# A change to a kernel

A Trainium2 kernel in Tile for eight cores. Each change is traced through the code before it is run; then its result is given, and at the end why.

## The inputs

From the reference program:

~~~python
kernel_name = 'mk_macaron_d1_jaxref_r8_0ca6c4'
~~~

The reference program's inputs, by name, type and shape, before any split over the cores:

~~~text
L0_attn_x: bfloat16 [8, 512, 128]
L0_attn_Wq: bfloat16 [128, 128]
L0_attn_bq: bfloat16 [128]
L0_attn_Wk: bfloat16 [128, 128]
L0_attn_bk: bfloat16 [128]
L0_attn_Wv: bfloat16 [128, 128]
L0_attn_bv: bfloat16 [128]
L0_attn_gamma: bfloat16 [128]
L0_attn_beta: bfloat16 [128]
L0_ffn_ln_gamma: bfloat16 [128]
L0_ffn_ln_beta: bfloat16 [128]
L0_ffn_router_w: bfloat16 [8, 128]
L0_ffn_gate_up_w: bfloat16 [8, 768, 128]
L0_ffn_down_w: bfloat16 [8, 128, 384]
L0_ffn_shared_gate_up_w: bfloat16 [256, 128]
L0_ffn_shared_down_w: bfloat16 [128, 128]
~~~

## The kernel

This version passes the check below.

~~~python
import contextlib
import heapq
import concourse.bass as bass
from concourse import mybir
from concourse import masks
F32 = mybir.dt.float32
BF = mybir.dt.bfloat16
ACTF = mybir.ActivationFunctionType
OP = mybir.AluOpType
AX = mybir.AxisListType
EPS = 1e-5
E = 8
NT = 4
RS = float(1.0 / 128.0 ** 0.5)
TB = ((-244450, 61950, -157950, -383650), (28700, -157550, -156450, -300800), (20050, -188900, -117800, -317100), (29650, 342000, -37250, 41200), (-185750, -186900, 14700, -37700), (360300, -23450, 257450, 25950), (-248400, -103400, -36350, -168500))
NU = {(1, 0): 0, (1, 1): 0, (1, 2): 0, (1, 3): 0, (2, 0): 0, (2, 1): 0, (2, 2): 0, (2, 3): 0}
CAPS = {'acc': 2, 'g': 2, 'misc': 4, 'u': 4}
PICK = {"('x1', 3)": 'DVE', "('xo', 0)": 'DVE', "('xo', 1)": 'DVE', 'eTa2': 'DVE', 'sca2': 'DVE', 'ys0f2t0': 'DVE', 'ys0f2t3': 'DVE', 'ys1f1t1': 'DVE', 'ys1f2t0': 'DVE', 'zTa0': 'DVE'}
EXPG = 1
OFF = {(1, 0, 1), (1, 0, 5), (1, 2, 3), (2, 0, 5), (2, 1, 2), (2, 1, 3), (2, 3, 5)}
RG1 = [(0, 1), (2, 3)]
RG2 = [(0, 1), (2, 3)]
EM1 = 0.36787944117144233
def input_shard_spec():
    return {"L0_attn_x": (("core_a", "core_b", "hbm"), None, None)}
LAT = {"PE": 190, "ACT": 140, "DVE": 130, "POOL": 110, "DMA": 0}
TICK, PHASE, WARM = 3413.0, 1874.0, 3060
class Psum:
    def __init__(self, cls, shape, dtype, name):
        self.cls, self.shape, self.dtype, self.name = cls, shape, dtype, name
        self.left = 0
        self.bank = None
        self.tile = None
    def __getitem__(self, k):
        return self.tile[k]
class Accum:
    def __init__(self, T, n):
        self.T, self.n, self.i = T, n, 0
    def mm(self, out, lhsT, rhs):
        self.T.matmul(out, lhsT=lhsT, rhs=rhs, start=self.i == 0, stop=self.i == self.n - 1, skip_group_check=True)
        self.i += 1
class Task:
    pass
class Sched:
    def __init__(self, classes):
        self.tasks = []
        self.writer, self.readers = {}, {}
        self.classes = classes
        self.tile = 0
        self.stage = 0
        self.seen = {}
    def at(self, stage, tile):
        self.stage, self.tile = stage, tile
    def op(self, eng, cost, fn, r=(), w=(), ps=(), at=0, bias=0, lat=None, tab=None):
        t = Task()
        k0 = (list(w) or [None])[0]
        k0 = k0[0] if isinstance(k0, tuple) and not isinstance(k0[0], str) else k0
        t.name = getattr(k0, 'name', None) or (k0.a[2] if hasattr(k0, 'a') else str(k0))
        t.opts = dict(zip(eng, cost)) if isinstance(eng, tuple) else {eng: cost}
        t.alts = dict(t.opts)
        if len(t.opts) > 1:
            t.name += str(self.seen.setdefault(t.name, 0)) if self.seen.get(t.name) else ""
            self.seen[t.name] = self.seen.get(t.name, 0) + 1
            e = PICK.get(t.name, eng[0])
            t.opts = {e: t.opts[e]}
        t.eng = None
        t.tab = tab
        t.fn, t.psum, t.ready, t.bias, t.lat = fn, tuple(ps), at, bias, lat
        t.idx = len(self.tasks)
        t.grp = (self.stage, self.tile)
        t.succ, t.end = [], None
        deps = set()
        for k in r:
            if k in self.writer:
                deps.add(self.writer[k])
            self.readers.setdefault(k, []).append(t)
        for k in w:
            if k in self.writer:
                deps.add(self.writer[k])
            deps.update(x for x in self.readers.get(k, ()) if x is not t)
            self.writer[k] = t
            self.readers[k] = []
        for p in t.psum:
            p.left += 1
        t.nd = len(deps)
        for d in deps:
            d.succ.append(t)
        self.tasks.append(t)
        return t
    def order(self):
        for t in reversed(self.tasks):
            c = min(t.opts.values())
            if "PE" in t.opts:
                c = c / 1.95
            l = t.lat if t.lat is not None else max(LAT[e] for e in t.opts)
            t.prio = c + t.bias + max((s.prio + l for s in t.succ), default=0)
        for t in self.tasks:
            t.prio += TB[t.grp[0]][t.grp[1]]
        free_at = {e: 0.0 for e in LAT}
        pool = list(range(8))
        used = dict.fromkeys(self.classes, 0)
        pend = {e: [] for e in LAT}
        ticks = {}
        table = ["silu"]
        def clock(now):
            k = int((now + PHASE) // TICK)
            if ticks.get(k - 1, 0) < WARM:
                return 1.2
            return 2.4 if ticks.get(k - 2, 0) < WARM else 1.95
        def cost(t, e, now):
            if e == "PE":
                return t.opts[e] / clock(now) + 3
            return t.opts[e] + (1283 if t.tab and t.tab != table[0] else 0)
        for t in self.tasks:
            if t.nd == 0:
                for e in t.opts:
                    pend[e].append(t)
        events = [0.0]
        out = []
        releases = []
        now = 0.0
        left = len(self.tasks)
        busy = dict.fromkeys(LAT, 0.0)
        while left:
            while releases and releases[0][0] <= now:
                _, _, p = heapq.heappop(releases)
                pool.append(p.bank)
                used[p.cls] -= 1
            progress = True
            while progress:
                progress = False
                for e in LAT:
                    while free_at[e] <= now:
                        best = None
                        for t in pend[e]:
                            if t.ready > now:
                                continue
                            need = [p for p in t.psum if p.bank is None]
                            if need and (not pool or used[need[0].cls] >= self.classes[need[0].cls]):
                                continue
                            if any(max(now, free_at[o]) + t.opts[o] < now + t.opts[e] for o in t.opts if o != e):
                                continue
                            if best is None or (t.prio, -t.idx) > (best.prio, -best.idx):
                                best = t
                        if best is None:
                            break
                        t = best
                        for o in t.opts:
                            pend[o].remove(t)
                        progress = True
                        t.eng = e
                        for p in t.psum:
                            if p.bank is None:
                                p.bank = pool.pop(0)
                                used[p.cls] += 1
                        c = cost(t, e, now)
                        table[0] = t.tab or table[0]
                        if e == "PE":
                            k = int((now + PHASE) // TICK)
                            ticks[k] = ticks.get(k, 0) + t.opts[e]
                        busy[e] += c
                        t.end = now + c
                        lt = LAT[e] if t.lat is None else t.lat
                        free_at[e] = t.end
                        heapq.heappush(events, t.end)
                        out.append((now, t.idx, t))
                        left -= 1
                        for p in t.psum:
                            p.left -= 1
                            if p.left == 0:
                                heapq.heappush(releases, (t.end + lt, id(p), p))
                                heapq.heappush(events, t.end + lt)
                        for s in t.succ:
                            s.nd -= 1
                            lat = lt if not (e == "PE" and "PE" in s.opts) else 0
                            s.ready = max(s.ready, t.end + lat)
                            heapq.heappush(events, s.ready)
                            if s.nd == 0:
                                for o in s.opts:
                                    pend[o].append(s)
            nxt = None
            while events:
                v = heapq.heappop(events)
                if v > now:
                    nxt = v
                    break
            if nxt is None:
                if not left:
                    break
                nxt = min([t.ready for e in LAT for t in pend[e] if t.ready > now], default=None)
                assert nxt is not None, "schedule stuck"
            now = nxt
        out.sort(key=lambda z: (z[0], z[1]))
        self.end = max(t.end for t in self.tasks)
        self.busy = busy
        self.ticks = ticks
        return out
def c_pe(n):
    return n
def c_act(n, ptr=0):
    return 52 + n / 1.2 + 93 * ptr
def c_dve(n, rate=0.96, ptr=0):
    return 69 + n / rate + 60 * ptr
def c_pool(n):
    return 50 + n * 2.07
def c_dve2(n):
    return 69 + n / 1.92
def kernel(tc, ins, outs):
    nc = tc.nc
    V, S, P, T = nc.vector, nc.scalar, nc.gpsimd, nc.tensor
    ENG = {"DVE": V, "POOL": P}
    x = ins["L0_attn_x"]
    stack = contextlib.ExitStack()
    with stack:
        cp = stack.enter_context(tc.tile_pool(name="const", bufs=1))
        wp = stack.enter_context(tc.tile_pool(name="work", bufs=1))
        pp = stack.enter_context(tc.tile_pool(name="psum", bufs=1, space=bass.MemoryType.PSUM))
        stack.enter_context(tc.manual_schedule())
        class Lazy:
            def __init__(self, shape, dtype, name, tag=None):
                self.a = (shape, dtype, name, tag)
                self.t = None
            def __getitem__(self, k):
                if self.t is None:
                    sh, dt, nm, tg = self.a
                    self.t = wp.tile(sh, dt, name=nm, tag=tg or nm)
                return self.t[k]
        dummy = cp.tile([128, 512], BF, name="dummy")
        V.memset(dummy[:], 0.0)
        xb = cp.tile([128, NT, 128], BF, name="xb")
        xv = x[0].rearrange("(a p) d -> p a d", p=128)
        nc.sync.dma_start(out=xb[:, 0:1, :], in_=xv[:, 0:1, :])
        nc.sync.dma_start(out=xb[:, 1:NT, :], in_=xv[:, 1:NT, :])
        ident = cp.tile([128, 128], BF, name="ident")
        masks.make_identity(nc, ident[:])
        mhalf = cp.tile([128, NT], F32, name="mhalf")
        P.memset(mhalf[:], -0.5)
        grow = cp.tile([1, 2, 128], BF, name="grow")
        cols = cp.tile([128, 2], F32, name="cols")
        for i, nm in enumerate(("L0_ffn_ln_gamma", "L0_ffn_ln_beta")):
            nc.scalar.dma_start(out=grow[:, i, :], in_=ins[nm][:].unsqueeze(0))
        rw = cp.tile([8, 128], BF, name="rw")
        nc.scalar.dma_start(out=rw[:], in_=ins["L0_ffn_router_w"][:, :])
        junk = cp.tile([128, 2], F32, name="junk")
        S.activation(junk[:, 0:1], dummy[:, 0:1], ACTF.Silu)
        guT = cp.tile([128, E, 768], BF, name="guT")
        sguT = cp.tile([128, 256], BF, name="sguT")
        dT = cp.tile([128, 3, E, 128], BF, name="dT")
        sdT = cp.tile([128, 128], BF, name="sdT")
        wqT = cp.tile([128, 128], BF, name="wqT")
        wkT = cp.tile([128, 128], BF, name="wkT")
        wvT = cp.tile([128, 128], BF, name="wvT")
        def tr(o, i):
            nc.sync.dma_start_transpose(out=o, in_=i)
        gu, dw = ins["L0_ffn_gate_up_w"], ins["L0_ffn_down_w"]
        for a, b in ((0, 2), (2, 5), (5, 8)):
            tr(guT[:, a:b, :].rearrange("p e f -> p (e f)"), gu[a:b].rearrange("e f d -> (e f) d"))
            tr(dT[:, :, a:b, :].rearrange("p j e d -> p j (e d)"), dw[a:b].rearrange("e d f -> (e d) f"))
        tr(sguT[:], ins["L0_ffn_shared_gate_up_w"][:, :])
        tr(sdT[:], ins["L0_ffn_shared_down_w"][:, :])
        tr(wqT[:], ins["L0_attn_Wq"][:, :])
        tr(wkT[:], ins["L0_attn_Wk"][:, :])
        tr(wvT[:], ins["L0_attn_Wv"][:, :])
        brow = cp.tile([128, 3, 128], BF, name="brow")
        P.memset(brow[:], 0.0)
        for i, nm in enumerate(("L0_attn_bq", "L0_attn_bk", "L0_attn_bv")):
            nc.sync.dma_start(out=brow[0:1, i, :], in_=ins[nm][:].unsqueeze(0))
        ag = cp.tile([128, 128], BF, name="ag")
        ab = cp.tile([128, 128], BF, name="ab")
        nc.sync.dma_start(out=ag[:], in_=ins["L0_attn_gamma"][:].partition_broadcast(128))
        nc.sync.dma_start(out=ab[:], in_=ins["L0_attn_beta"][:].partition_broadcast(128))
        identh = cp.tile([128, 128], BF, name="identh")
        one2 = cp.tile([128, 2], F32, name="one2")
        V.memset(one2[:, 0:1], -1.0)
        V.memset(one2[:, 1:2], 1.0)
        ones = cp.tile([128, 128], BF, name="ones")
        V.memset(ones[:], 1.0)
        lng, lnb = cols[:, 0:1], cols[:, 1:2]
        rwT = cp.tile([128, 8], BF, name="rwT")
        x1 = cp.tile([128, NT, 128], F32, name="x1")
        x2 = cp.tile([128, NT, 128], BF, name="x2")
        xo = cp.tile([128, NT, 128], BF, name="xo")
        every = [cp.tile([64, 8, 256], BF, name=f"every{t}") for t in range(NT)]
        sc_ = Sched(CAPS)
        op = sc_.op
        warm = Psum("misc", [128, 512], F32, "warm")
        def do_warm(n):
            T.matmul(warm[:, 0:n], lhsT=dummy[:, 0:128], rhs=dummy[:, 0:n], start=True, stop=True)
        for i in range(4):
            op("PE", 512, lambda: do_warm(512), ps=[warm], w=["warm"], at=500)
        for i in range(14):
            op("PE", 128, lambda: do_warm(128), ps=[warm], w=["warm"], at=500, bias=-200000)
        col_ps = Psum("misc", [128, 2], F32, "col_ps")
        def mm_col():
            for i in range(2):
                T.matmul(col_ps[:, i:i + 1], lhsT=grow[:, i, :], rhs=ones[0:1, 0:1], start=True, stop=True)
        op("PE", 16, mm_col, ps=[col_ps], w=[col_ps], at=3350)
        op("DVE", 80, lambda: V.tensor_copy(cols[:], col_ps[:, :]), ps=[col_ps], r=[col_ps], w=["lnc"])
        rwT_ps = Psum("misc", [128, 8], BF, "rwT_ps")
        op("PE", 8, lambda: T.transpose(rwT_ps[:, :], rw[:], ident[0:8, 0:8]), ps=[rwT_ps], w=[rwT_ps], at=5000)
        op("DVE", 80, lambda: V.tensor_copy(rwT[:], rwT_ps[:, :]), ps=[rwT_ps], r=[rwT_ps], w=["rwT"])
        op("DVE", 110, lambda: V.tensor_scalar(identh[:], ident[:], 0.5, None, OP.mult), w=["identh"], at=1500)
        op("DMA", 0, None, w=["sgu"], at=13800)
        op("DMA", 0, None, w=["sd0"], at=14850)
        op("DVE", 110, lambda: V.tensor_scalar(sdT[:], sdT[:], 0.5, None, OP.mult), r=["sd0"], w=["sd"])
        for e in range(E):
            op("DMA", 0, None, w=[("gu", e)], at=4950 if e < 2 else 8400 if e < 5 else 12000)
            op("DMA", 0, None, w=[("d", e)], at=5900 if e < 2 else 9700 if e < 5 else 13300)
        op("DMA", 0, None, w=["wqkv"], at=21000)
        for t in range(NT):
            op("DMA", 0, None, w=[("xb", t)], at=2150 if t == 0 else 3270)
        def evac(n, dst, src, r, w, ps):
            def fn():
                if t.eng == "ACT":
                    S.copy(dst(), src())
                else:
                    V.tensor_copy(dst(), src())
            t = op(("ACT", "DVE"), (c_act(n), c_dve(n)), fn, r=r, w=w, ps=ps)
        def rstd(src, key, tag, double, ps=()):
            mv = Lazy([128, 2], F32, "mv" + tag)
            rs = Lazy([128, 1], F32, "rs" + tag)
            st = Lazy([128, 6], F32, "st" + tag)
            op("DVE", 202, lambda: V.bn_stats(st[:, :], src()), r=key if isinstance(key, list) else [key], w=[st], ps=ps)
            op("DVE", 75, lambda: V.bn_aggr(mv[:, :], st[:, :]), r=[st], w=[mv])
            c0, c1 = (1.0 + EPS, EPS * EPS) if double else (1.0, EPS)
            op("POOL", 151, lambda: P.tensor_scalar(rs[:, :], mv[:, 1:2], c0, c1, OP.mult, OP.add), r=[mv], w=[rs])
            op("POOL", 505, lambda: P.tensor_tensor(rs[:, :], rs[:, :], mhalf[:, 0:1], OP.pow), r=[rs], w=[rs])
            return mv, rs
        def normed(dst, src, skey, mv, rs):
            def f():
                V.tensor_scalar(dst[:, :], src(), mv[:, 0:1], rs[:, :], OP.subtract, OP.mult)
            op("DVE", 240, f, r=[skey, rs, mv], w=[dst])
        def ffn_pre(t, src, skey, f):
            tag = f"f{f}t{t}"
            sv = lambda: src[:, t, :]
            mv, rs = rstd(sv, skey, tag, True)
            xn = Lazy([128, 128], BF, "xn" + tag)
            normed(xn, sv, skey, mv, rs)
            nT_ps = Psum("misc", [128, 128], BF, "nTps" + tag)
            op("PE", 128, lambda: T.transpose(nT_ps[:, :], xn[:, :], ident[:]), r=[xn], w=[nT_ps], ps=[nT_ps])
            nT = Lazy([128, 128], BF, "nT" + tag)
            op("ACT", c_act(128, 2), lambda: S.activation(nT[:, :], nT_ps[:, :], ACTF.Identity, bias=lnb, scale=lng),
               r=[nT_ps, "lnc"], w=[nT], ps=[nT_ps])
            return nT
        def router(tiles, nTs, f):
            n = len(tiles)
            tag = f"f{f}r{tiles[0]}"
            lg = Psum("misc", [128, n, 8], F32, "lg" + tag)
            def mm_l():
                for i, nT in enumerate(nTs):
                    T.matmul(lg[:, i, :], lhsT=nT[:, :], rhs=rwT[:], start=True, stop=True)
            op("PE", 8 * n + 40, mm_l, r=nTs + ["rwT"], w=[(lg, i) for i in range(n)], ps=[lg])
            lk = [(lg, i) for i in range(n)]
            sm = lambda nm, k=8: Lazy([128, n, k], F32, nm + tag)
            M8, D, msk, top, R, a_, b_, e_ = (sm(q) for q in ("M8", "D", "msk", "top", "R", "ea", "eb", "ex"))
            Z, Z1, th = sm("Z", 1), sm("Z1", 1), sm("th", 1)
            comb = Lazy([128, n, 8], BF, "comb" + tag)
            c8 = 69 + 8 * n / 0.96
            def bc(a):
                return a.to_broadcast([128, n, 8])
            for i in range(n):
                op("DVE", 73, lambda i=i: V.max(M8[:, i, :], lg[:, i, :]), r=[(lg, i)], w=[(M8, i)], ps=[lg])
            mk = [(M8, i) for i in range(n)]
            op("DVE", c8, lambda: V.tensor_tensor(D[:, :, :], M8[:, :, :], bc(M8[:, :, 0:1]), OP.subtract), r=mk, w=[D])
            op("DVE", c8, lambda: V.tensor_tensor(msk[:, :, :], lg[:, :, :], bc(M8[:, :, 1:2]), OP.is_ge), r=lk + mk, w=[msk], ps=[lg])
            op("DVE", c8, lambda: V.tensor_tensor(top[:, :, :], lg[:, :, :], bc(M8[:, :, 0:1]), OP.is_ge), r=lk + mk, w=[top], ps=[lg])
            op("DVE", c8, lambda: V.scalar_tensor_tensor(R[:, :, :], msk[:, :, :], 0.5, top[:, :, :], OP.mult, OP.subtract), r=[msk, top], w=[R])
            op("ACT", 190, lambda: S.activation(a_[:, :, :], D[:, :, :], ACTF.Silu, bias=one2[:, 0:1]), r=[D], w=[a_], tab="silu")
            op("ACT", 190, lambda: S.activation(b_[:, :, :], D[:, :, :], ACTF.Silu, bias=one2[:, 1:2], scale=-1.0), r=[D], w=[b_], tab="silu")
            op("DVE", 69 + 50 * n, lambda: V.reciprocal(b_[:, :, :], b_[:, :, :]), r=[b_], w=[b_])
            op("DVE", c8, lambda: V.scalar_tensor_tensor(e_[:, :, :], a_[:, :, :], -1.0, b_[:, :, :], OP.mult, OP.mult), r=[a_, b_], w=[e_])
            op("DVE", c8, lambda: V.tensor_reduce(Z[:, :, 0], e_[:, :, :], AX.X, OP.add), r=[e_], w=[Z])
            op("DVE", 85, lambda: V.reciprocal(Z1[:, :, :], Z[:, :, :]), r=[Z], w=[Z1])
            op("DVE", 72, lambda: V.scalar_tensor_tensor(Z[:, :, :], e_[:, :, 1:2], EM1, Z1[:, :, :], OP.subtract, OP.mult), r=[e_, Z1], w=[Z])
            op("ACT", 96, lambda: S.activation(th[:, :, :], Z[:, :, :], ACTF.Tanh, scale=0.5), r=[Z], w=[th], tab="silu")
            op("DVE", c8, lambda: V.tensor_tensor(R[:, :, :], R[:, :, :], bc(th[:, :, :]), OP.mult), r=[R, th], w=[R])
            op("DVE", c8, lambda: V.scalar_tensor_tensor(comb[:, :, :], msk[:, :, :], 0.5, R[:, :, :], OP.mult, OP.add), r=[msk, R], w=[comb])
            return comb
        def ffn(t, src, skey, dkey, f, nT, comb, ci):
            tag = f"f{f}t{t}"
            nq = 2 - NU.get((f, t), 1)
            fac = Lazy([128, E, 128], BF, "fac" + tag, f"fac{t}")
            if nq < 2:
                cT_ps = Psum("misc", [8, 128], F32, "cTps" + tag)
                op("PE", 128, lambda: T.matmul(cT_ps[:, :], lhsT=comb[:, ci, :], rhs=identh[:], start=True, stop=True), r=[comb, "identh"], w=[cT_ps], ps=[cT_ps])
                cT = Lazy([8, 128], BF, "cT" + tag)
                evac(128, lambda: cT[:, :], lambda: cT_ps[:, :], [cT_ps], [cT], [cT_ps])
                cd = nc.dram_tensor("cd" + tag, [8, 128], BF)
                cbs = Lazy([128, E, 128], BF, "cbs" + tag, f"cbs{t}")
                op("DMA", 380, lambda: nc.sync.dma_start(out=cd[:, :], in_=cT[:, :]), r=[cT], w=["cd" + tag], lat=1900)
                op("DMA", 380, lambda: nc.sync.dma_start(out=cbs[:, 4 * nq:, :], in_=cd[4 * nq:, :].partition_broadcast(128)),
                   r=["cd" + tag], w=[cbs], lat=2100 + 360 * (2 - nq))
            yp = [Psum("acc", [128, 4, 128], F32, f"yp{q}" + tag) for q in range(nq)]
            ys = [Lazy([128, 4, 128], BF, f"ys{q}" + tag, f"ys{q}t{t}") for q in range(nq)]
            for q in range(2):
                if q >= nq:
                    fo = op(("POOL", "DVE"), (1000, 340), None, r=[cbs, nT], w=[(fac, q)])
                    fo.fn = lambda fo=fo, q=q: ENG[fo.eng].tensor_tensor(
                        fac[:, q * 4:q * 4 + 4, :], cbs[:, q * 4:q * 4 + 4, :], nT[:, :].unsqueeze(1).to_broadcast([128, 4, 128]), OP.mult)
                else:
                    op("POOL", 1000, lambda q=q: P.tensor_tensor(
                        fac[:, q * 4:q * 4 + 4, :], identh[:].unsqueeze(1).to_broadcast([128, 4, 128]),
                        comb[:, ci, q * 4:q * 4 + 4].unsqueeze(2).to_broadcast([128, 4, 128]), OP.mult), r=[comb, "identh"], w=[(fac, q)])
            acc = Psum("acc" if nq < 2 else "misc", [128, 128], F32, "acc" + tag)
            blocks = [(-1, 0)] + [(e, j) for e in range(E) for j in range(3)]
            grps = [blocks[0:1]] + [blocks[i:i + 4] for i in range(1, 25, 4)]
            aa = Accum(T, 2 + 4 * nq + 12 * (2 - nq))
            ay = [Accum(T, 12) for q in range(nq)]
            akeys = []
            ylast = [(yp[nq - 1], g) for g in range(3 * nq - 2, 3 * nq + 1)] if nq else []
            def acc_op(cols, fn, r):
                akeys.append((acc, len(akeys)))
                op("PE", cols, fn, r=list(r) + ylast, w=[akeys[-1]], ps=[acc])
            def mm_f(q):
                for e in range(4 * q, 4 * q + 4):
                    aa.mm(acc[:, :], fac[:, e, :], ys[q][:, e % 4, :])
            for gi, grp in enumerate(grps):
                k = len(grp)
                gp = Psum("g", [128, 4, 128], F32, f"gp{gi}" + tag)
                up = Psum("u", [128, 4, 128], F32, f"up{gi}" + tag)
                s = Lazy([128, 4, 128], BF, f"s{gi}" + tag, f"s{gi}t{t}")
                h = Lazy([128, 4, 128], BF, f"h{gi}" + tag, f"h{gi}t{t}")
                q = (gi - 1) // 3
                wu = gi > 0 and q >= nq
                def mm_g(grp=grp, gp=gp):
                    for b_, (e, j) in enumerate(grp):
                        lw = sguT[:, 0:128] if e < 0 else guT[:, e, j * 128:(j + 1) * 128]
                        T.matmul(gp[:, b_, :], lhsT=lw, rhs=nT[:, :], start=True, stop=True)
                def mm_u(grp=grp, up=up, wu=wu):
                    for b_, (e, j) in enumerate(grp):
                        lw = sguT[:, 128:256] if e < 0 else guT[:, e, 384 + j * 128:384 + (j + 1) * 128]
                        T.matmul(up[:, b_, :], lhsT=lw, rhs=fac[:, e, :] if wu else nT[:, :], start=True, stop=True)
                es = sorted({e for e, _ in grp})
                gk = ["sgu"] if es == [-1] else [("gu", e) for e in es]
                op("PE", k * 128, mm_g, r=[nT] + gk, w=[gp], ps=[gp])
                op("ACT", c_act(k * 128), lambda k=k, s=s, gp=gp: S.activation(s[:, 0:k, :], gp[:, 0:k, :], ACTF.Silu), r=[gp], w=[s], ps=[gp], tab="silu")
                op("PE", k * 128, mm_u, r=[nT] + gk + ([(fac, q)] if wu else []), w=[up], ps=[up])
                if (f, t, gi) in OFF:
                    uc = Lazy([128, 4, 128], BF, f"uc{gi}" + tag, f"uct{t}")
                    op("ACT", c_act(512), lambda uc=uc, up=up: S.copy(uc[:, :, :], up[:, :, :]), r=[up], w=[uc], ps=[up])
                    op("POOL", 1110, lambda uc=uc, s=s, h=h: P.tensor_tensor(h[:, :, :], uc[:, :, :], s[:, :, :], OP.mult), r=[uc, s], w=[h])
                else:
                    op("DVE", c_dve(k * 128), lambda k=k, s=s, h=h, up=up: V.tensor_tensor(h[:, 0:k, :], up[:, 0:k, :], s[:, 0:k, :], OP.mult),
                       r=[up, s], w=[h], ps=[up])
                if gi == 0:
                    h0 = h
                    continue
                dk = [h] + [("d", e) for e in es]
                if wu:
                    def mm_n(grp=grp, h=h):
                        for b_, (e, j) in enumerate(grp):
                            aa.mm(acc[:, :], h[:, b_, :], dT[:, j, e, :])
                    acc_op(k * 128, mm_n, dk)
                    continue
                def mm_d(grp=grp, h=h, y=yp[q], ay=ay[q]):
                    for b_, (e, j) in enumerate(grp):
                        ay.mm(y[:, e % 4, :], h[:, b_, :], dT[:, j, e, :])
                op("PE", k * 128, mm_d, r=dk, w=[(yp[q], gi)], ps=[yp[q]])
                if gi % 3 == 0:
                    evac(512, lambda q=q: ys[q][:, :, :], lambda q=q: yp[q][:, :, :], [(yp[q], g) for g in (gi - 2, gi - 1, gi)], [ys[q]], [yp[q]])
            acc_op(128, lambda: aa.mm(acc[:, :], h0[:, 0, :], sdT[:]), [h0, "sd", "identh"])
            acc_op(128, lambda: aa.mm(acc[:, :], ident[:], src[:, t, :]), [skey])
            for q in range(nq):
                acc_op(4 * 128, lambda q=q: mm_f(q), [ys[q], (fac, q)])
            if f == 1:
                evac(128, lambda: x1[:, t, :], lambda: acc[:, :], akeys, [dkey], [acc])
            else:
                evac(128, lambda: xo[:, t, :], lambda: acc[:, :], akeys, [dkey], [acc])
            return acc, akeys
        def attn(tiles, accs):
            exps = []
            st_ = {}
            for t in tiles:
                sc_.at(2, t)
                tag = f"a{t}"
                k1 = ("x1", t)
                sv = lambda t=t: x1[:, t, :]
                acc, akeys = accs[t]
                mv, rs = rstd(lambda acc=acc: acc[:, :], akeys, tag, False, ps=[acc])
                zb = Lazy([128, 128], BF, "zb" + tag)
                normed(zb, sv, k1, mv, rs)
                x1b = Lazy([128, 128], F32, "x1b" + tag)
                op("POOL", 381, lambda t=t, x1b=x1b: P.tensor_tensor(x1b[:, :], x1[:, t, :], ab[:], OP.add),
                   r=[k1], w=[x1b], bias=-3000)
                zT_ps = Psum("misc", [128, 128], BF, "zTps" + tag)
                op("PE", 128, lambda zT_ps=zT_ps, zb=zb: T.transpose(zT_ps[:, :], zb[:, :], ident[:]), r=[zb], w=[zT_ps], ps=[zT_ps])
                zT = Lazy([128, 128], BF, "zT" + tag)
                evac(128, lambda zT=zT: zT[:, :], lambda zT_ps=zT_ps: zT_ps[:, :], [zT_ps], [zT], [zT_ps])
                qkv_ps = Psum("misc", [128, 3, 128], F32, "qkvps" + tag)
                def mm_q(qkv_ps=qkv_ps, zT=zT):
                    for i, wt in enumerate((wqT, wkT)):
                        T.matmul(qkv_ps[:, i, :], lhsT=wt[:], rhs=zT[:, :], start=True, stop=False)
                        T.matmul(qkv_ps[:, i, :], lhsT=brow[:, i, :], rhs=ones[:], start=False, stop=True)
                    T.matmul(qkv_ps[:, 2, :], lhsT=zT[:, :], rhs=wvT[:], start=True, stop=False)
                    T.matmul(qkv_ps[:, 2, :], lhsT=ones[:], rhs=brow[:, 2, :], start=False, stop=True)
                op("PE", 6 * 128, mm_q, r=[zT, "wqkv"], w=[qkv_ps], ps=[qkv_ps])
                qkv = Lazy([128, 3, 128], BF, "qkv" + tag)
                evac(384, lambda qkv=qkv: qkv[:, :, :], lambda qkv_ps=qkv_ps: qkv_ps[:, :, :], [qkv_ps], [qkv], [qkv_ps])
                s_ps = Psum("misc", [128, 128], F32, "sps" + tag)
                op("PE", 128, lambda s_ps=s_ps, qkv=qkv: T.matmul(s_ps[:, :], lhsT=qkv[:, 0, :], rhs=qkv[:, 1, :], start=True, stop=True),
                   r=[qkv], w=[s_ps], ps=[s_ps])
                sc = Lazy([128, 128], F32, "sc" + tag)
                evac(128, lambda sc=sc: sc[:, :], lambda s_ps=s_ps: s_ps[:, :], [s_ps], [sc], [s_ps])
                tk = Lazy([128, 32], F32, "tk" + tag)
                cur, ck = sc, sc
                for r in range(4):
                    op("DVE", 202, lambda r=r, cur=cur, tk=tk: V.max(tk[:, r * 8:(r + 1) * 8], cur[:, :]), r=[ck], w=[(tk, r)])
                    if r < 3:
                        nxt = Lazy([128, 128], F32, f"scr{r}" + tag)
                        op("DVE", 202, lambda r=r, cur=cur, nxt=nxt, tk=tk: V.match_replace(nxt[:, :], tk[:, r * 8:(r + 1) * 8], cur[:, :], -3.0e38),
                           r=[ck, (tk, r)], w=[nxt])
                        cur, ck = nxt, nxt
                nb = Lazy([128, 1], F32, "nb" + tag)
                op("POOL", 175, lambda nb=nb, tk=tk: P.tensor_scalar(nb[:, :], tk[:, 0:1], -RS, None, OP.mult), r=[(tk, 0)], w=[nb])
                ex = Lazy([128, 128], F32, "aex" + tag)
                exps.append((ex, sc, nb))
                st_[t] = (zb, x1b, qkv, sc, tk, ex)
            for grp in (exps,) if EXPG == 2 else [[z] for z in exps]:
                def do_exp(grp=grp):
                    for ex, sc, nb in grp:
                        S.activation(ex[:, :], sc[:, :], ACTF.Exp, bias=nb[:, :], scale=RS)
                op("ACT", len(grp) * 293, do_exp, r=[z for ex, sc, nb in grp for z in (sc, nb)], w=[z[0] for z in grp], tab="exp")
            for t in tiles:
                sc_.at(5, t)
                tag = f"a{t}"
                zb, x1b, qkv, sc, tk, ex = st_[t]
                em = Lazy([128, 128], BF, "em" + tag)
                rsum = Lazy([128, 1], F32, "rsum" + tag)
                op("DVE", c_dve(128, ptr=1), lambda em=em, sc=sc, tk=tk, ex=ex, rsum=rsum: V.scalar_tensor_tensor(
                    em[:, :], sc[:, :], tk[:, 31:32], ex[:, :], OP.is_ge, OP.mult, accum_out=rsum[:, :]),
                   r=[sc, ex, (tk, 3)], w=[em, rsum])
                op("DVE", 77, lambda rsum=rsum: V.reciprocal(rsum[:, :], rsum[:, :]), r=[rsum], w=[rsum])
                eT_ps = Psum("misc", [128, 128], BF, "eTps" + tag)
                op("PE", 128, lambda eT_ps=eT_ps, em=em: T.transpose(eT_ps[:, :], em[:, :], ident[:]), r=[em], w=[eT_ps], ps=[eT_ps])
                eT = Lazy([128, 128], BF, "eT" + tag)
                evac(128, lambda eT=eT: eT[:, :], lambda eT_ps=eT_ps: eT_ps[:, :], [eT_ps], [eT], [eT_ps])
                o_ps = Psum("misc", [128, 128], F32, "ops" + tag)
                op("PE", 128, lambda o_ps=o_ps, eT=eT, qkv=qkv: T.matmul(o_ps[:, :], lhsT=eT[:, :], rhs=qkv[:, 2, :], start=True, stop=True),
                   r=[eT, qkv], w=[o_ps], ps=[o_ps])
                o = Lazy([128, 128], F32, "o" + tag)
                o1 = Lazy([128, 128], F32, "o1" + tag)
                op("ACT", c_act(128, 1), lambda o=o, o_ps=o_ps, rsum=rsum: S.mul(o[:, :], o_ps[:, :], rsum[:, :]), r=[o_ps, rsum], w=[o], ps=[o_ps])
                op("DVE", c_dve(128), lambda o=o, o1=o1: V.scalar_tensor_tensor(o1[:, :], o[:, :], 0.01, o[:, :], OP.mult, OP.max), r=[o], w=[o1])
                za = op(("POOL", "DVE"), (381, 202), None, r=[o1, zb], w=[o])
                za.fn = lambda za=za, o=o, o1=o1, zb=zb: ENG[za.eng].tensor_tensor(o[:, :], o1[:, :], zb[:, :], OP.add)
                mv2, rs2 = rstd(lambda o=o: o[:, :], o, tag + "b", False)
                op("DVE", c_dve(128, ptr=1), lambda o=o, o1=o1, mv2=mv2: V.scalar_tensor_tensor(o1[:, :], o[:, :], mv2[:, 0:1], ag[:], OP.subtract, OP.mult),
                   r=[o, mv2], w=[o1])
                op("DVE", c_dve(128, ptr=1), lambda t=t, o1=o1, rs2=rs2, x1b=x1b: V.scalar_tensor_tensor(x2[:, t, :], o1[:, :], rs2[:, :], x1b[:, :], OP.mult, OP.add),
                   r=[o1, rs2, x1b], w=[("x2", t)])
        accs = {}
        def ffn_all(src, skey, dkey, f, rgroups):
            for tiles in rgroups:
                nTs = []
                for t in tiles:
                    sc_.at(3 * (f - 1), t)
                    nTs.append(ffn_pre(t, src, (skey, t), f))
                sc_.at(3 * (f - 1), tiles[0])
                comb = router(tiles, nTs, f)
                for i, t in enumerate(tiles):
                    sc_.at(3 * (f - 1) + (1 if f == 1 else 1), t)
                    accs[t] = ffn(t, src, (skey, t), (dkey, t), f, nTs[i], comb, i)
        ffn_all(xb, "xb", "x1", 1, RG1)
        for p in range(0, NT, 2):
            attn((p, p + 1), accs)
        ffn_all(x2, "x2", "xo", 2, RG2)
        cc_box = []
        def open_cc():
            cc_box.append(stack.enter_context(tc.collective(replica_groups=[list(range(8))], shared_outs=[ev[:] for ev in every], sems=NT)))
        def gather(t):
            cc = cc_box[0]
            cc.remote_dma_broadcast_einops(every[t][:], xo[:, t, :], remote_sem=cc.sems[t], repeat="R (q i) f -> S q R (i f)", sizes={"i": 2})
            cc.wait_inc(cc.sems[t], 16, acquire=[every[t][:]])
        def store(t):
            nc.sync.dma_start(out=outs[0][:, t * 128:(t + 1) * 128, :].rearrange("r (q i) d -> q r (i d)", i=2), in_=every[t][:])
        sc_.at(6, 0)
        op("POOL", 100, open_cc, w=["cc"], at=26000)
        for t in range(NT):
            sc_.at(6, t)
            op("POOL", 200, lambda t=t: gather(t), r=["cc", ("xo", t)], w=[("ev", t)], lat=3200)
            op("DMA", 50, lambda t=t: store(t), r=[("ev", t)])
        plan = sc_.order()
        print("planned", sc_.end, sc_.busy)
        for _, _, t in plan:
            if t.fn is None:
                continue
            for p in t.psum:
                if p.tile is None:
                    p.tile = pp.tile(p.shape, p.dtype, name=p.name, tag=f"bank{p.bank}")
            t.fn()
~~~

## The check

Each version is built for the chip and then run in the instruction-level simulator with its race detector on. The run must end, and the outputs must be finite and agree with the reference within bounds. A version can fail by a data race, a semaphore race, a deadlock, NaN or inf, wrong values, a read of memory that it has not written, or a refusal by the build. The simulator fills memory that was never written with NaN and refuses most reads of bytes that still belong to an earlier tile. Tile gives a tile its slot at its first write; tiles of one tag take their slots in the order in which the code first writes them, while other ready work may be reordered; a deadlock over slots is found when the kernel is built.

## Change 1, to the kernel above

~~~diff
--- before.py
+++ after.py
@@ -13,7 +13,6 @@
 NT = 4
 RS = float(1.0 / 128.0 ** 0.5)
 TB = ((-244450, 61950, -157950, -383650), (28700, -157550, -156450, -300800), (20050, -188900, -117800, -317100), (29650, 342000, -37250, 41200), (-185750, -186900, 14700, -37700), (360300, -23450, 257450, 25950), (-248400, -103400, -36350, -168500))
-NU = {(1, 0): 0, (1, 1): 0, (1, 2): 0, (1, 3): 0, (2, 0): 0, (2, 1): 0, (2, 2): 0, (2, 3): 0}
 CAPS = {'acc': 2, 'g': 2, 'misc': 4, 'u': 4}
 PICK = {"('x1', 3)": 'DVE', "('xo', 0)": 'DVE', "('xo', 1)": 'DVE', 'eTa2': 'DVE', 'sca2': 'DVE', 'ys0f2t0': 'DVE', 'ys0f2t3': 'DVE', 'ys1f1t1': 'DVE', 'ys1f2t0': 'DVE', 'zTa0': 'DVE'}
 EXPG = 1
@@ -316,14 +315,17 @@
                 else:
                     V.tensor_copy(dst(), src())
             t = op(("ACT", "DVE"), (c_act(n), c_dve(n)), fn, r=r, w=w, ps=ps)
-        def rstd(src, key, tag, double, ps=()):
+        def rstd(src, key, tag, double, ps=(), er=None):
             mv = Lazy([128, 2], F32, "mv" + tag)
             rs = Lazy([128, 1], F32, "rs" + tag)
             st = Lazy([128, 6], F32, "st" + tag)
             op("DVE", 202, lambda: V.bn_stats(st[:, :], src()), r=key if isinstance(key, list) else [key], w=[st], ps=ps)
             op("DVE", 75, lambda: V.bn_aggr(mv[:, :], st[:, :]), r=[st], w=[mv])
             c0, c1 = (1.0 + EPS, EPS * EPS) if double else (1.0, EPS)
-            op("POOL", 151, lambda: P.tensor_scalar(rs[:, :], mv[:, 1:2], c0, c1, OP.mult, OP.add), r=[mv], w=[rs])
+            if er is not None:
+                op("POOL", 151, lambda: P.tensor_tensor(rs[:, :], mv[:, 1:2], er[:, :], OP.add), r=[mv, er], w=[rs])
+            else:
+                op("POOL", 151, lambda: P.tensor_scalar(rs[:, :], mv[:, 1:2], c0, c1, OP.mult, OP.add), r=[mv], w=[rs])
             op("POOL", 505, lambda: P.tensor_tensor(rs[:, :], rs[:, :], mhalf[:, 0:1], OP.pow), r=[rs], w=[rs])
             return mv, rs
         def normed(dst, src, skey, mv, rs):
@@ -354,7 +356,7 @@
             sm = lambda nm, k=8: Lazy([128, n, k], F32, nm + tag)
             M8, D, msk, top, R, a_, b_, e_ = (sm(q) for q in ("M8", "D", "msk", "top", "R", "ea", "eb", "ex"))
             Z, Z1, th = sm("Z", 1), sm("Z1", 1), sm("th", 1)
-            comb = Lazy([128, n, 8], BF, "comb" + tag)
+            comb = Lazy([128, n, 8], F32, "comb" + tag)
             c8 = 69 + 8 * n / 0.96
             def bc(a):
                 return a.to_broadcast([128, n, 8])
@@ -378,33 +380,13 @@
             return comb
         def ffn(t, src, skey, dkey, f, nT, comb, ci):
             tag = f"f{f}t{t}"
-            nq = 2 - NU.get((f, t), 1)
-            fac = Lazy([128, E, 128], BF, "fac" + tag, f"fac{t}")
-            if nq < 2:
-                cT_ps = Psum("misc", [8, 128], F32, "cTps" + tag)
-                op("PE", 128, lambda: T.matmul(cT_ps[:, :], lhsT=comb[:, ci, :], rhs=identh[:], start=True, stop=True), r=[comb, "identh"], w=[cT_ps], ps=[cT_ps])
-                cT = Lazy([8, 128], BF, "cT" + tag)
-                evac(128, lambda: cT[:, :], lambda: cT_ps[:, :], [cT_ps], [cT], [cT_ps])
-                cd = nc.dram_tensor("cd" + tag, [8, 128], BF)
-                cbs = Lazy([128, E, 128], BF, "cbs" + tag, f"cbs{t}")
-                op("DMA", 380, lambda: nc.sync.dma_start(out=cd[:, :], in_=cT[:, :]), r=[cT], w=["cd" + tag], lat=1900)
-                op("DMA", 380, lambda: nc.sync.dma_start(out=cbs[:, 4 * nq:, :], in_=cd[4 * nq:, :].partition_broadcast(128)),
-                   r=["cd" + tag], w=[cbs], lat=2100 + 360 * (2 - nq))
+            nq = 2
             yp = [Psum("acc", [128, 4, 128], F32, f"yp{q}" + tag) for q in range(nq)]
             ys = [Lazy([128, 4, 128], BF, f"ys{q}" + tag, f"ys{q}t{t}") for q in range(nq)]
-            for q in range(2):
-                if q >= nq:
-                    fo = op(("POOL", "DVE"), (1000, 340), None, r=[cbs, nT], w=[(fac, q)])
-                    fo.fn = lambda fo=fo, q=q: ENG[fo.eng].tensor_tensor(
-                        fac[:, q * 4:q * 4 + 4, :], cbs[:, q * 4:q * 4 + 4, :], nT[:, :].unsqueeze(1).to_broadcast([128, 4, 128]), OP.mult)
-                else:
-                    op("POOL", 1000, lambda q=q: P.tensor_tensor(
-                        fac[:, q * 4:q * 4 + 4, :], identh[:].unsqueeze(1).to_broadcast([128, 4, 128]),
-                        comb[:, ci, q * 4:q * 4 + 4].unsqueeze(2).to_broadcast([128, 4, 128]), OP.mult), r=[comb, "identh"], w=[(fac, q)])
-            acc = Psum("acc" if nq < 2 else "misc", [128, 128], F32, "acc" + tag)
+            acc = Psum("misc", [128, 128], F32, "acc" + tag)
             blocks = [(-1, 0)] + [(e, j) for e in range(E) for j in range(3)]
             grps = [blocks[0:1]] + [blocks[i:i + 4] for i in range(1, 25, 4)]
-            aa = Accum(T, 2 + 4 * nq + 12 * (2 - nq))
+            aa = Accum(T, 2 + 4 * nq)
             ay = [Accum(T, 12) for q in range(nq)]
             akeys = []
             ylast = [(yp[nq - 1], g) for g in range(3 * nq - 2, 3 * nq + 1)] if nq else []
@@ -413,7 +395,7 @@
                 op("PE", cols, fn, r=list(r) + ylast, w=[akeys[-1]], ps=[acc])
             def mm_f(q):
                 for e in range(4 * q, 4 * q + 4):
-                    aa.mm(acc[:, :], fac[:, e, :], ys[q][:, e % 4, :])
+                    aa.mm(acc[:, :], identh[:], ys[q][:, e % 4, :])
             for gi, grp in enumerate(grps):
                 k = len(grp)
                 gp = Psum("g", [128, 4, 128], F32, f"gp{gi}" + tag)
@@ -421,24 +403,24 @@
                 s = Lazy([128, 4, 128], BF, f"s{gi}" + tag, f"s{gi}t{t}")
                 h = Lazy([128, 4, 128], BF, f"h{gi}" + tag, f"h{gi}t{t}")
                 q = (gi - 1) // 3
-                wu = gi > 0 and q >= nq
                 def mm_g(grp=grp, gp=gp):
                     for b_, (e, j) in enumerate(grp):
                         lw = sguT[:, 0:128] if e < 0 else guT[:, e, j * 128:(j + 1) * 128]
                         T.matmul(gp[:, b_, :], lhsT=lw, rhs=nT[:, :], start=True, stop=True)
-                def mm_u(grp=grp, up=up, wu=wu):
+                def mm_u(grp=grp, up=up):
                     for b_, (e, j) in enumerate(grp):
                         lw = sguT[:, 128:256] if e < 0 else guT[:, e, 384 + j * 128:384 + (j + 1) * 128]
-                        T.matmul(up[:, b_, :], lhsT=lw, rhs=fac[:, e, :] if wu else nT[:, :], start=True, stop=True)
+                        T.matmul(up[:, b_, :], lhsT=lw, rhs=nT[:, :], start=True, stop=True)
                 es = sorted({e for e, _ in grp})
                 gk = ["sgu"] if es == [-1] else [("gu", e) for e in es]
                 op("PE", k * 128, mm_g, r=[nT] + gk, w=[gp], ps=[gp])
                 op("ACT", c_act(k * 128), lambda k=k, s=s, gp=gp: S.activation(s[:, 0:k, :], gp[:, 0:k, :], ACTF.Silu), r=[gp], w=[s], ps=[gp], tab="silu")
-                op("PE", k * 128, mm_u, r=[nT] + gk + ([(fac, q)] if wu else []), w=[up], ps=[up])
+                op("PE", k * 128, mm_u, r=[nT] + gk, w=[up], ps=[up])
                 if (f, t, gi) in OFF:
                     uc = Lazy([128, 4, 128], BF, f"uc{gi}" + tag, f"uct{t}")
                     op("ACT", c_act(512), lambda uc=uc, up=up: S.copy(uc[:, :, :], up[:, :, :]), r=[up], w=[uc], ps=[up])
-                    op("POOL", 1110, lambda uc=uc, s=s, h=h: P.tensor_tensor(h[:, :, :], uc[:, :, :], s[:, :, :], OP.mult), r=[uc, s], w=[h])
+                    hm = op(("POOL", "DVE"), (1110, 340), None, r=[uc, s], w=[h])
+                    hm.fn = lambda hm=hm, uc=uc, s=s, h=h: ENG[hm.eng].tensor_tensor(h[:, :, :], uc[:, :, :], s[:, :, :], OP.mult)
                 else:
                     op("DVE", c_dve(k * 128), lambda k=k, s=s, h=h, up=up: V.tensor_tensor(h[:, 0:k, :], up[:, 0:k, :], s[:, 0:k, :], OP.mult),
                        r=[up, s], w=[h], ps=[up])
@@ -446,22 +428,24 @@
                     h0 = h
                     continue
                 dk = [h] + [("d", e) for e in es]
-                if wu:
-                    def mm_n(grp=grp, h=h):
-                        for b_, (e, j) in enumerate(grp):
-                            aa.mm(acc[:, :], h[:, b_, :], dT[:, j, e, :])
-                    acc_op(k * 128, mm_n, dk)
-                    continue
                 def mm_d(grp=grp, h=h, y=yp[q], ay=ay[q]):
                     for b_, (e, j) in enumerate(grp):
                         ay.mm(y[:, e % 4, :], h[:, b_, :], dT[:, j, e, :])
                 op("PE", k * 128, mm_d, r=dk, w=[(yp[q], gi)], ps=[yp[q]])
                 if gi % 3 == 0:
-                    evac(512, lambda q=q: ys[q][:, :, :], lambda q=q: yp[q][:, :, :], [(yp[q], g) for g in (gi - 2, gi - 1, gi)], [ys[q]], [yp[q]])
+                    def weigh(ev, q):
+                        cw = comb[:, ci, 4 * q:4 * q + 4]
+                        if ev.eng == "ACT":
+                            for b_ in range(4):
+                                S.mul(ys[q][:, b_, :], yp[q][:, b_, :], cw[:, b_:b_ + 1])
+                        else:
+                            V.tensor_tensor(ys[q][:, :, :], yp[q][:, :, :], cw.unsqueeze(2).to_broadcast([128, 4, 128]), OP.mult)
+                    ev = op(("ACT", "DVE"), (4 * c_act(128, 1), c_dve(512)), None, r=[comb] + [(yp[q], g) for g in (gi - 2, gi - 1, gi)], w=[ys[q]], ps=[yp[q]])
+                    ev.fn = lambda ev=ev, q=q: weigh(ev, q)
             acc_op(128, lambda: aa.mm(acc[:, :], h0[:, 0, :], sdT[:]), [h0, "sd", "identh"])
             acc_op(128, lambda: aa.mm(acc[:, :], ident[:], src[:, t, :]), [skey])
             for q in range(nq):
-                acc_op(4 * 128, lambda q=q: mm_f(q), [ys[q], (fac, q)])
+                acc_op(4 * 128, lambda q=q: mm_f(q), [ys[q], "identh"])
             if f == 1:
                 evac(128, lambda: x1[:, t, :], lambda: acc[:, :], akeys, [dkey], [acc])
             else:
@@ -529,7 +513,6 @@
                 op("DVE", c_dve(128, ptr=1), lambda em=em, sc=sc, tk=tk, ex=ex, rsum=rsum: V.scalar_tensor_tensor(
                     em[:, :], sc[:, :], tk[:, 31:32], ex[:, :], OP.is_ge, OP.mult, accum_out=rsum[:, :]),
                    r=[sc, ex, (tk, 3)], w=[em, rsum])
-                op("DVE", 77, lambda rsum=rsum: V.reciprocal(rsum[:, :], rsum[:, :]), r=[rsum], w=[rsum])
                 eT_ps = Psum("misc", [128, 128], BF, "eTps" + tag)
                 op("PE", 128, lambda eT_ps=eT_ps, em=em: T.transpose(eT_ps[:, :], em[:, :], ident[:]), r=[em], w=[eT_ps], ps=[eT_ps])
                 eT = Lazy([128, 128], BF, "eT" + tag)
@@ -539,11 +522,19 @@
                    r=[eT, qkv], w=[o_ps], ps=[o_ps])
                 o = Lazy([128, 128], F32, "o" + tag)
                 o1 = Lazy([128, 128], F32, "o1" + tag)
-                op("ACT", c_act(128, 1), lambda o=o, o_ps=o_ps, rsum=rsum: S.mul(o[:, :], o_ps[:, :], rsum[:, :]), r=[o_ps, rsum], w=[o], ps=[o_ps])
-                op("DVE", c_dve(128), lambda o=o, o1=o1: V.scalar_tensor_tensor(o1[:, :], o[:, :], 0.01, o[:, :], OP.mult, OP.max), r=[o], w=[o1])
-                za = op(("POOL", "DVE"), (381, 202), None, r=[o1, zb], w=[o])
-                za.fn = lambda za=za, o=o, o1=o1, zb=zb: ENG[za.eng].tensor_tensor(o[:, :], o1[:, :], zb[:, :], OP.add)
-                mv2, rs2 = rstd(lambda o=o: o[:, :], o, tag + "b", False)
+                zr = Lazy([128, 128], F32, "zr" + tag)
+                op("POOL", 381, lambda zr=zr, zb=zb, rsum=rsum: P.tensor_tensor(zr[:, :], zb[:, :], rsum[:, :].to_broadcast([128, 128]), OP.mult),
+                   r=[zb, rsum], w=[zr])
+                er = Lazy([128, 1], F32, "er" + tag)
+                def do_er(er=er, rsum=rsum):
+                    P.tensor_tensor(er[:, :], rsum[:, :], rsum[:, :], OP.mult)
+                    P.tensor_scalar(er[:, :], er[:, :], EPS, None, OP.mult)
+                op("POOL", 300, do_er, r=[rsum], w=[er])
+                op("DVE", c_dve(128), lambda o1=o1, o_ps=o_ps: V.scalar_tensor_tensor(o1[:, :], o_ps[:, :], 0.01, o_ps[:, :], OP.mult, OP.max),
+                   r=[o_ps], w=[o1], ps=[o_ps])
+                za = op(("POOL", "DVE"), (381, 202), None, r=[o1, zr], w=[o])
+                za.fn = lambda za=za, o=o, o1=o1, zr=zr: ENG[za.eng].tensor_tensor(o[:, :], o1[:, :], zr[:, :], OP.add)
+                mv2, rs2 = rstd(lambda o=o: o[:, :], o, tag + "b", False, er=er)
                 op("DVE", c_dve(128, ptr=1), lambda o=o, o1=o1, mv2=mv2: V.scalar_tensor_tensor(o1[:, :], o[:, :], mv2[:, 0:1], ag[:], OP.subtract, OP.mult),
                    r=[o, mv2], w=[o1])
                 op("DVE", c_dve(128, ptr=1), lambda t=t, o1=o1, rs2=rs2, x1b=x1b: V.scalar_tensor_tensor(x2[:, t, :], o1[:, :], rs2[:, :], x1b[:, :], OP.mult, OP.add),
~~~

### Trace

1. Inventory, in diff order.
 - `NU` is deleted.
 - `rstd` gains `er`; when given, it replaces the POOL `tensor_scalar` by a `tensor_tensor` over `mv[:, 1:2]` and `er`, both [128,1] F32.
 - `comb` turns from BF to F32.
 - In `ffn`, `nq = 2`; the `fac`, `cT`, `cd`, `cbs` buffers and their DMAs go; `acc` is class "misc"; `aa` counts `2 + 4 * nq`.
 - `mm_f` uses `identh` as lhsT; `mm_u` loses `wu`.
 - The OFF product becomes a two-engine op.
 - The `mm_n` branch goes; the `ys` evacuation becomes `weigh`.
 - In `attn`, the `rsum` reciprocal and the `S.mul` out of `o_ps` go; `zr` [128,128] F32 and `er` [128,1] F32 are added; the leaky step reads `o_ps`.

2. Does removing `NU` alter the structure? Every listed value was 0, so `2 - NU.get((f, t), 1)` was already 2 for all eight (f,t). The `cbs`/`cT` and `wu` branches were dead, so no DRAM round trip or wait is lost. `acc` was already "misc".

3. Accumulation count: `Accum(T, 2 + 4 * nq)` gives 10. The calls are one for `h0`, one for `src`, then four per `mm_f(0)` and four per `mm_f(1)`: 2 + 8 = 10. `start` falls on i = 0 and `stop` on i = 9. The plan may permute the acc ops, but `self.i` advances when `fn` runs, so the first emitted call carries `start`. The old formula, 2 + 8 + 0, was the same.

4. Weights: formerly `fac` = identh × comb, a diagonal of 0.5·comb, times `ys`. Now `ys` = comb × `yp` per token row, and `identh` supplies the 0.5. A token is the partition of `yp`, since lhsT is `h` with tokens in its columns, and `comb[:, ci, e]` is indexed by the same partition. For q = 1, b_ = 3, the column is 4·1 + 3 = 7, which is expert 7. The values agree up to bf16 rounding.

5. Operands of `weigh`: on ACT, `S.mul(ys[q][:, b_, :], yp[q][:, b_, :], cw[:, b_:b_ + 1])` has one PSUM input and an F32 [128,1] scale, which the new `comb` dtype supplies. On DVE, `tensor_tensor` takes `yp` from PSUM and `cw` from SBUF: one PSUM tensor. The op lists `comb` and all three `(yp[q], g)` keys as reads, so its place in the plan follows `comb`'s writer. `ev.eng` is set in `order()` before `fn` is called.

6. Did the `fac` removal drop a needed dependency? `mm_f` reads `ys[q]` and `identh`; both are listed. `comb` is first written by the router's last DVE op, emitted earlier through the graph. The tag `ys0t0` is shared by f=1 and f=2; f=2 is reached through `x1`, evacuated after f=1's `mm_f`, so the old tile has no reader still to be emitted.

7. `hm`: `PICK` has no `h...` key, so `eng[0]`, POOL, is chosen, as before. Its inputs `uc` and `s` are SBUF tiles, so POOL meets no PSUM. Space shrinks: four `fac` tags of 2048 bytes per partition go, while `zr` adds four of 512.

8. Could the planner stick on banks? The caps total 12 over a pool of 8, as before. `weigh` holds `yp` only for its own run and needs no further bank, and `acc` still waits for `ylast`. One Pool producer per half is gone, and nothing new holds a bank. The simulated times shift, but the lines show no new hold-and-wait.

9. Attention algebra: `em` is unnormalised, `rsum` is its row sum r. `o_ps` = r·o; leaky is positively homogeneous and r ≥ 1, because the row maximum contributes exp(0). `zr` = r·z, so `o` = r(leaky+z). The mean scales by r and the variance by r². `er` = EPS·r², so `(var + er)^-0.5` is 1/r times the old factor. The result is unchanged, provided the leaky step computes what it names.

10. `do_er` writes `er` and then rewrites it in place on POOL. Each core works on its own 16 partitions, and both instructions use the same partitions. `zr` and `er` are written before `za` and `rstd` read them, by their listed keys. The removed reciprocal leaves `rsum` raw, and both remaining readers want it raw.

11. The leaky step: `V.scalar_tensor_tensor(o1[:, :], o_ps[:, :], 0.01, o_ps[:, :], OP.mult, OP.max)`. Where do in0 and in1 live? `o_ps = Psum("misc", [128, 128], F32, ...)`, so both tensor inputs are PSUM. Before, `S.mul` put `o` into SBUF and both inputs were that SBUF tile. The Trainium skill's PSUM page allows a VectorE instruction at most one tensor input from PSUM; given two, the chip reads the second as zeros without an error. The exceptions are pointer scalars and the match-value pairs. Here 0.01 is an immediate and `in1` is a full tensor, so no exception applies.

12. Does naming the same bytes twice excuse it? The rule counts tensor inputs, not distinct tensors, and nothing in the line merges them. Every other DVE op on PSUM in the kernel (`msk`, `top`, `h`, `weigh`) pairs one PSUM tensor with SBUF. The fault is met for t = 0 already, on every schedule.

13. What shape would it take? A builder that holds to the hardware rule refuses the instruction. If it did not, the zeros would give max(0.01·o, 0), which is finite and wrong for both signs. The printed lines do not show whether the builder checks this.

14. Weighing: the FFN rewrite, counts, dependencies and algebra close. The only fault found is the two-PSUM-input `scalar_tensor_tensor`, certain and present at build time. A refusal is the likeliest first failure, ahead of wrong values; a pass remains possible if neither builder nor simulator enforces the rule.

Verdict before the run: the build refuses it (chance of passing: 27 in 100).

### Result

The version was refused by the build.

~~~text
AssertionError: scalar_tensor_tensor: in0 and in1 cannot both be in PSUM; an instruction reads at most one non-scalar input from PSUM (copy one to SBUF first)
~~~

## Trying a fix

Step 11 found this fault. The message's `in0` and `in1` are the two `o_ps[:, :]` operands of the leaky `scalar_tensor_tensor`. A repair has to put the product into SBUF first; a plain, unscaled copy into `o` keeps the deferred normalisation.

~~~diff
--- before.py
+++ after.py
@@ -531,6 +531,6 @@
                     P.tensor_scalar(er[:, :], er[:, :], EPS, None, OP.mult)
                 op("POOL", 300, do_er, r=[rsum], w=[er])
-                op("DVE", c_dve(128), lambda o1=o1, o_ps=o_ps: V.scalar_tensor_tensor(o1[:, :], o_ps[:, :], 0.01, o_ps[:, :], OP.mult, OP.max),
-                   r=[o_ps], w=[o1], ps=[o_ps])
+                op("ACT", c_act(128), lambda o=o, o_ps=o_ps: S.copy(o[:, :], o_ps[:, :]), r=[o_ps], w=[o], ps=[o_ps])
+                op("DVE", c_dve(128), lambda o=o, o1=o1: V.scalar_tensor_tensor(o1[:, :], o[:, :], 0.01, o[:, :], OP.mult, OP.max), r=[o], w=[o1])
                 za = op(("POOL", "DVE"), (381, 202), None, r=[o1, zr], w=[o])
                 za.fn = lambda za=za, o=o, o1=o1, zr=zr: ENG[za.eng].tensor_tensor(o[:, :], o1[:, :], zr[:, :], OP.add)
~~~

Both inputs of the leaky step become the SBUF tile `o`, and the copy has one PSUM input. `za` rewrites `o` only after the leaky read, by the keys `o` and `o1`. No buffer is added, since `o` already exists. The remaining risk is a fault that the refusal hid: the changed plan may order tiles of a shared tag such as `uct1` differently, or `weigh` may meet a rule. The algebra holds, so a pass is likely. Chance of passing: 83 in 100.

The patched version passed the check.

The pass confirms that the refusal is gone and that nothing it hid fails the check; the patched version was not run on a chip. The patch cures the fault. It gives up the direct PSUM read: one ACT step returns, without the `rsum` scale. "A repair has to put the product into SBUF first" is too strong: one DVE instruction could have written 0.01 times `o_ps` into SBUF, and a second could have taken the maximum of that and `o_ps`, each with one PSUM input. The unscaled product need not have been copied. The rest of change 1 was tested only together.

## Why change 1 failed

The deciding rule is that one VectorE instruction takes at most one tensor input from PSUM; the Trainium skill's PSUM page states it, and the builder enforces it.

Before the change, `S.mul(o[:, :], o_ps[:, :], rsum[:, :])` evacuated the matmul into SBUF. Deferring the division by `rsum` needed only the scale to go, but the evacuation went with it, and that was what kept the max step legal.

On a chip. The build refuses this version, so no program exists and nothing reaches a chip.

The trace in hindsight. The forecast was right. Step 11 decided it by asking where both inputs live, and step 12 dismissed the excuse that they are the same bytes.

One claim in step 12 is too wide: "Every other DVE op on PSUM in the kernel (`msk`, `top`, `h`, `weigh`) pairs one PSUM tensor with SBUF". `V.max(M8[:, i, :], lg[:, i, :])`, `V.bn_stats` on `acc` and the `V.tensor_copy` evacuations read a single PSUM tensor and pair it with nothing. The conclusion stands, since none reads two.

The message settles step 13's doubt: the builder does check this. The counts of steps 3 and 8 recount to 10 and 12. The trace named no second fault, and the pass of the patched version, which keeps the FFN rewrite and the deferred `rsum`, agrees with steps 2 to 10.

To carry over. When a change removes the copy that moved a matmul result from PSUM to SBUF, check each VectorE instruction that now reads the PSUM tile directly: it may take only one tensor input from PSUM, even when both operands are the same tile.
